# A change to a kernel

A Trainium2 kernel in raw Bass. Each change is traced through the code before it is run; then its result is given, and at the end why.

## The inputs

From the reference program:

~~~python
kernel_name = 'mk_gnn_resnorm_d4_gnn_r8_5d72dd'
~~~

The reference program's inputs, by name, type and shape:

~~~text
x: float32 [6250, 128]
src: int32 [106250]
dst: int32 [106250]
edge_attr_32: float32 [106250, 32]
edge_type_8: int32 [106250]
L0_gnn_coeffs_t: float32 [3]
L0_gnn_lin_weight: float32 [3, 128, 128]
L0_gnn_lin_bias: float32 [3, 128]
L0_gnn_att_src: float32 [3, 1, 4, 32]
L0_gnn_att_dst: float32 [3, 1, 4, 32]
L1_gnn_W1: float32 [160, 256]
L1_gnn_b1: float32 [256]
L1_gnn_g1: float32 [256]
L1_gnn_be1: float32 [256]
L1_gnn_W2: float32 [256, 128]
L1_gnn_b2: float32 [128]
L1_gnn_Wu: float32 [256, 128]
L1_gnn_bu: float32 [128]
L1_gnn_gu: float32 [128]
L1_gnn_beu: float32 [128]
L2_gnn_W: float32 [8, 128, 128]
L2_gnn_bias_term: float32 [8, 128]
L2_gnn_gate_weight: float32 [8, 128, 1]
L2_gnn_gate_bias: float32 [8, 1]
L2_gnn_loop_weight: float32 [128, 128]
L3_gnn_W: float32 [128, 128]
L3_gnn_att_src: float32 [1, 4, 32]
L3_gnn_att_dst: float32 [1, 4, 32]
L3_gnn_bias: float32 [128]
L3_gnn_gamma: float32 [128]
L3_gnn_beta: float32 [128]
~~~

## The kernel

This version passes the check below. Parts that the changes do not touch are left out, as marked.

~~~python
import concourse.bass as bass
from concourse import mybir
import numpy as np
from collections import namedtuple
from contextlib import ExitStack, contextmanager
F32 = mybir.dt.float32
I32 = mybir.dt.int32
ALU = mybir.AluOpType
ACT = mybir.ActivationFunctionType
AX = mybir.AxisListType
MAX_OVER_PARTITIONS = bass.bass_isa.ReduceOp.max
P = 128
F = 128
H = 4
C = F // H
HID = 2 * F
ED = 32
R = 8
T = 8
STACK = P // 32
GE = T * P
HOT_ON_ACT = 3
RING = 8
HALF = 4
# ... lines 25 to 30 stand in the diff
ONE, AS = F, F + 1
TAB = AS + 2 * H
SUMS = AS + H
EPS = 1e-5
SOFTMAX_EPS = 1e-16
SLOPE = 0.2
SPREAD = 20.0
BIG = 3.0e38
Shapes = namedtuple("Shapes", "N E NT NP NW NG NB NBATCH BN units")
Unit = namedtuple("Unit", "u first tiles after at")
def shapes_of(n, e):
    nb = 7
    nbatch = n // (P * nb) + 1
    nbatch += 1 - nbatch % 2
    nt = nbatch * nb
    ng = -(-e // (GE * HALF)) * HALF
    return Shapes(n, e, nt, nt * P, nt * P + P, ng, nb, nbatch, nb * P, units_of(n, e, nt, ng))
def units_of(n, e, nt, ng):
    sizes = []
    while nt - sum(sizes) > UNIT + 1:
        sizes.append(UNIT)
    left = nt - sum(sizes)
    sizes += [left - 2, 2] if left > 2 else [left]
    units, first, at = [], 0, -APART
    for u, m in enumerate(sizes):
        end = (first + m) * P
        after = ng - 1 if end >= n else min(ng - 1, -(-(end + SLACK) * e // (n * GE)) - 1)
        at = max(after, at + APART)
        units.append(Unit(u, first, m, after, at))
        first += m
    return tuple(units)
def least_bases(sh):
    need = np.zeros(sh.NG, np.float32)
    for unit in sh.units:
        need[unit.after + 1:] = (unit.first + unit.tiles) * P
    return need
def wait(eng, sem, value):
    if isinstance(value, int) and value <= 0:
        return
    eng.wait_ge(sem, value)
def uses_before(i, k):
    return (i - k) // 2
def uses_of(sh, k):
    return (sh.NBATCH + 1 - k) // 2
def sweep(eng, sh, stages):
    def at(n, parity):
        for fn, lag in stages:
            if not isinstance(n, int) or 0 <= n - lag < sh.NBATCH:
                fn(n - lag, (parity - lag) % 2)
    peeled = min(3, sh.NBATCH)
    for n in range(peeled):
        at(n, n % 2)
    if sh.NBATCH > peeled:
        with eng.Fori(1, (sh.NBATCH - 1) // 2) as j:
            for step in (1, 2):
                at(j * 2 + step, step % 2)
    if max(lag for _, lag in stages) == 1:
        at(sh.NBATCH, sh.NBATCH % 2)
class Net:
    def __init__(self, nc, ctx, sh, ins, out):
        self.nc, self.ctx, self.sh, self.ins, self.out = nc, ctx, sh, ins, out
        self.phases = 0
        def sb(name, shape, dt=F32):
            return ctx.enter_context(nc.sbuf_tensor(name, shape, dt))
        self.x = sb("x_nodes", [P, sh.NT, F])
        self.acc = sb("acc_t", [P, 2, sh.NW])
        self.den = self.acc[0:1 + H, 1, :]
        self.h_self = None
        self.src_i = sb("src_i", [P, sh.NG, T], I32)
        self.rel_i = sb("rel_i", [P, sh.NG, T], I32)
        self.reld = sb("reld_all", [P, sh.NG, T])
        self.adc = sb("adc", [P, sh.NT, 2 * H])
        self.att = sb("att", [P, sh.NT, 2 * H])
        self.degree = sb("degree", [P, sh.NT])
        self.ident = sb("ident", [P, P])
        self.iota_row = sb("iota_row", [P, P])
        self.iota_col = sb("iota_col", [P, 1])
        self.ones_row = sb("ones_row", [1, P])
        self.gat_w = [sb(f"gat_w{l}", [P, TAB]) for l in range(2)]
        self.gat_row = sb("gat_row", [P, 2, TAB])
# ... lines 111 to 123 left out
def phase(net, names, *rings):
# ... lines 125 to 134 left out
    with ExitStack() as ctx:
        def sb(name, shape, dt=F32):
            return ctx.enter_context(nc.sbuf_tensor(name + tag, shape, dt))
        def ps(name, shape):
            return ctx.enter_context(nc.psum_tensor(name + tag, shape, F32))
        scope = namedtuple("Scope", ["sb", "ps", "block"] + list(sems))
        with nc.Block() as block:
            yield scope(sb, ps, block, **sems)
# ... lines 143 to 153 left out
def norm_factors(nc, s, n, scale, shift, six, work):
# ... lines 155 to 176 left out
    dve.drain().then_inc(s.factors, 1)
def root(nc, s, n, scale, work):
    nc.scalar.wait_ge(s.variance, n)
    nc.scalar.activation(scale, work[:, 2, :], ACT.Sqrt).then_inc(s.rooted, 1)
    nc.scalar.wait_ge(s.factors, n)
# ... lines 182 to 195 left out
def first_tables(net):
    nc, sh, a = net.nc, net.sh, net.ins
# ... lines 198 to 201 left out
    with phase(net, names, ["x_in"], len(parts), ["stored"], TABS) as s:
# ... lines 203 to 230 left out
        px = [s.ps(f"px{k}", [P, UNIT, P]) for k in range(2)]
        ph = [s.ps(f"ph{k}", [P, UNIT, 2 * P]) for k in range(2)]
        pw = s.ps("pw", [P, 512])
        pb = s.ps("pb", [P, 512])
# ... lines 235 to 286 left out
        def _(pe):
# ... lines 288 to 293 left out
            def multiply(u):
                pe.wait_ge(s.xt_ready, u + 1)
                wait(pe, s.evacuated, u - 1)
                for t in range(parts[u].stop - parts[u].start):
                    end = nc.tensor.matmul(ph[u % 2][:, t, 0:TAB], xt[:, u % 2, t, :], net.gat_w[0][:, :], start=True, stop=True)
                end.then_inc(s.product, 1)
# ... lines 300 to 308 left out
            for u in range(max(len(parts), INNER_AT + 4)):
                if u < len(parts):
                    multiply(u)
# ... lines 312 to 322 left out
        def _(dve):
# ... lines 324 to 328 left out
            def evacuate(u):
# ... lines 330 to 401 left out
            for u in range(len(parts)):
                evacuate(u)
# ... lines 404 to 436 left out
    nc, sh = net.nc, net.sh
# ... lines 438 to 452 left out
def segment_max(net, keep_self):
    nc, sh, a = net.nc, net.sh, net.ins
    names = ["started", "loaded", "gathered", "spread_over", "head_done", "c_done", "sp_passed",
             "pool_passed", "dve_passed"]
    with phase(net, names) as s:
        idx = s.sb("idx", [P, T], I32)
        drow = s.sb("drow", [P, GE], I32)
        rows = s.sb("rows", [P, T, TAB])
# ... lines 461 to 466 left out
        p_as = s.ps("p_as", [P, GE])
# ... lines 468 to 482 left out
        def _(pool):
            def body():
                with pool.Fori(0, sh.NG) as g:
                    pool.wait_ge(s.loaded, (g + 1) * 32)
                    pool.sem_inc(s.pool_passed, 1)
                    for t in range(T):
                        pool.indirect_dma_start(
                            out=rows[:, t, :], out_offset=None, in_=net.gat_table[:, :],
# ... lines 491 to 494 left out
        def _(pe):
            def body():
                with pe.Fori(0, sh.NG) as g:
                    pe.wait_ge(s.gathered, (g + 1) * 16 * T)
                    for h in range(H):
                        wait(pe, s.head_done, g * H + h)
                        for t in range(T):
                            last = nc.tensor.matmul(p_as[:, t * P:(t + 1) * P], rows[:, t, AS + h:AS + h + 1].broadcast_to([P, P]),
# ... lines 503 to 539 left out
def run_units(sh, step, pieces):
    for fn, lag in pieces:
        for unit in sh.units:
            if unit.at + lag == step:
                fn(unit)
def drive(sh, stages, pieces):
    most = max([lag for _, lag in stages] + [lag for _, lag in pieces] + [0])
    for step in range(max(sh.NG, sh.units[-1].at + 1) + most):
        for stage, lag in stages:
            if 0 <= step - lag < sh.NG:
                stage(step - lag)
        run_units(sh, step, pieces)
def drive_units(sh, pieces):
    for unit in sh.units:
        for fn, _ in pieces:
# ... lines 555 to 604 left out
def gat_pass(net, layer):
    nc, sh, a = net.nc, net.sh, net.ins
    last = layer == 1
    names = ["always", "weights_in", "adc_stored", "w_done", "onehot", "turned_onehot", "adc_gathered", "logits", "weights_ready",
             "messages", "summed", "sums_copied", "sums_turned", "added", "index_in", "pool_passed", "sp_passed", "dve_passed", "act_passed", "pe_passed",
             "node_sums", "variance", "rooted", "factors", "inner_normed", "normed", "x_turned", "xt_ready", "node_product", "tab_done",
             "stored0", "stored1", "self_logits", "self_weights"]
    with phase(net, names, ["gathered"], RING, ["operands_in"], HALF) as s:
# ... lines 613 to 615 left out
        rows = s.sb("rows", [P, RING, T, TAB])
        hot = s.sb("hot", [P, HALF, T, P])
# ... lines 618 to 640 left out
        p_adc = [s.ps(f"p_adc{k}", [P, T, 64]) for k in range(2)]
        p_sum = s.ps("p_sum", [P, 512])
        p_turn = s.ps("p_turn", [P, 512])
        p_keep = s.ps("p_keep", [P, 4, P])
        p_weight = s.ps("p_weight", [P, 2, T, H])
        p_node = [s.ps(f"p_node{k}", [P, 512]) for k in range(2)]
# ... lines 647 to 657 left out
        def _(sp):
# ... lines 659 to 673 left out
            def load_slow(g):
# ... lines 675 to 677 left out
                sp.wait_ge(s.added, (g + 1) * sh.NT)
                sp.sem_inc(s.sp_passed, 1)
            sp.dma_start(net.adc_table[0:sh.NP, :].rearrange("(t p) c -> p t c", p=P), net.adc[:, :, :]).then_inc(s.adc_stored, 16)
            pieces = [(store_out if last else store_table, 9 + HALF)]
# ... lines 682 to 687 left out
            def fast():
                drive(sh, [(load, 0)], pieces)
            def slow():
                slow_visits(sp, sh, load_slow, None)
                drive_units(sh, pieces)
# ... lines 693 to 697 left out
        def _(pool):
            def gather(n):
                wait(pool, s.summed, n - RING + 1)
                for t in range(T):
                    pool.indirect_dma_start(
                        out=rows[:, n % RING, t, :], out_offset=None, in_=net.gat_table[:, :],
                        in_offset=bass.IndirectOffsetOnAxis(ap=net.src_i[:, n, t:t + 1], axis=0),
                    ).then_inc(s.gathered[n % RING], 16)
            def gather_slow(g):
                pool.wait_ge(s.index_in, (g + 1) * 48)
                pool.sem_inc(s.pool_passed, 1)
                for t in range(T):
                    pool.indirect_dma_start(
                        out=rows[:, 0, t, :], out_offset=None, in_=net.gat_table[:, :],
                        in_offset=bass.IndirectOffsetOnAxis(ap=idx[:, t:t + 1], axis=0),
                    ).then_inc(s.gathered[0], 16)
            def fast():
                drive(sh, [(gather, 0)], [])
# ... lines 716 to 719 left out
        def _(dve):
            def by_head(ap):
                return ap.rearrange("p t (h c) -> p t h c", c=C)
            def one_hot(n):
# ... lines 724 to 727 left out
                nc.vector.tensor_tensor(hot[:, half, :, :], tiled(net.reld[:, n, :], T, P), over_tiles(p_iota, T, P), ALU.is_equal).then_inc(s.onehot, 1)
# ... lines 729 to 743 left out
            def logits(n):
                dve.wait_ge(s.adc_gathered, n + 1)
                dve.wait_ge(s.gathered[n % RING], (n // RING + 1) * 16 * T)
                wait(dve, s.weights_ready, n - 1)
                leaky(n % 2, rows[:, n % RING, :, AS:AS + H])
            def weigh(n):
                dve.wait_ge(s.weights_ready, n + 1)
                hr = rows[:, n % RING, :, 0:F].rearrange("p t (h c) -> p t h c", c=C)
                wt = p_weight[:, n % 2, :, :].unsqueeze(3).broadcast_to([P, T, H, C])
                nc.vector.tensor_tensor(hr, hr, wt, ALU.mult).then_inc(s.messages, 1)
            def add(n):
                first = window(dve, net, n)
                dve.wait_ge(s.sums_turned, n + 1)
                part, dpart = net.acc[:, 0, bass.ds(first, P)], net.den[:, bass.ds(first, P)]
                nc.vector.tensor_tensor(part, part, p_turn[:, 0:P], ALU.add)
                nc.vector.tensor_tensor(dpart, dpart, p_turn[0:1 + H, P:2 * P], ALU.add)
                dve.drain().then_inc(s.added, 1)
# ... lines 761 to 790 left out
            def factors(unit):
                dve.wait_ge(s.rooted, (2 if last else 1) * unit.u + 1)
                refine(nc, scale, shift, work, unit.tiles)
                dve.drain().then_inc(s.factors, 1)
            def residual(unit):
# ... lines 796 to 807 left out
            def outer_factors(unit):
                dve.wait_ge(s.rooted, 2 * unit.u + 2)
                refine(nc, scale, shift, work, unit.tiles)
                dve.drain().then_inc(s.factors, 1)
            def evacuate(unit):
# ... lines 813 to 819 left out
            def slow_group(g):
# ... lines 821 to 823 left out
                nc.vector.tensor_copy(rows[:, 1, :, ONE], rows[:, 0, :, ONE])
            def slow_window(v, k):
# ... lines 826 to 828 left out
                nc.vector.tensor_tensor(hot[:, 0, :, :], tiled(reld[:, :], T, P), over_tiles(p_iota, T, P), ALU.is_equal)
# ... lines 830 to 835 left out
                leaky(0, rows[:, 0, :, AS:AS + H])
                dve.wait_ge(s.weights_ready, v + 1)
                hr = [rows[:, q, :, 0:F].rearrange("p t (h c) -> p t h c", c=C) for q in range(2)]
# ... lines 839 to 842 left out
                part, dpart = net.acc[:, 0, bass.ds(k * P, P)], net.den[:, bass.ds(k * P, P)]
                nc.vector.tensor_tensor(part, part, p_turn[:, 0:P], ALU.add)
                nc.vector.tensor_tensor(dpart, dpart, p_turn[0:1 + H, P:2 * P], ALU.add)
                dve.drain().then_inc(s.added, 1)
# ... lines 847 to 867 left out
            pieces = [(divide, 4), (factors, 5)]
            pieces += [(residual, 6), (outer_factors, 7)] if last else [(evacuate, 8)]
            def fast():
                drive(sh, [(logits, 1), (one_hot, 0), (weigh, 1), (add, 2)], pieces)
            def slow():
                slow_visits(dve, sh, slow_group, slow_window)
                drive_units(sh, pieces)
            pick(dve, net, fast, slow)
        @s.block.scalar
        def _(act):
            def weights(n):
# ... lines 879 to 882 left out
                nc.scalar.activation(rows[:, n % RING, :, AS:AS + H], zk, ACT.Exp)
                nc.scalar.activation(p_weight[:, k, :, :], zk, ACT.Exp).then_inc(s.weights_ready, 1)
            def copy_sums(n):
                act.wait_ge(s.summed, n + 1)
                wait(act, s.sums_turned, n - 1)
                nc.scalar.copy(sums[:, n % 2, :], p_sum[:, 0:SUMS]).then_inc(s.sums_copied, 1)
            def root(unit):
                act.wait_ge(s.variance, (2 if last else 1) * unit.u + 1)
                nc.scalar.activation(scale[:, 0:unit.tiles], work[:, 2, 0:unit.tiles], ACT.Sqrt).then_inc(s.rooted, 1)
            def inner_normalise(unit):
                act.wait_ge(s.factors, 2 * unit.u + 1)
# ... lines 894 to 899 left out
            def normalise(unit):
                act.wait_ge(s.factors, 2 * unit.u + 2 if last else unit.u + 1)
# ... lines 902 to 905 left out
            def copy_x(unit):
                act.wait_ge(s.x_turned, unit.u + 1)
                nc.scalar.copy(xt[:, 0:unit.tiles, :], pa[:, 0:unit.tiles, :]).then_inc(s.xt_ready, 1)
            def slow_window(v, k):
# ... lines 910 to 912 left out
                nc.scalar.activation(rows[:, 1, :, AS:AS + H], zk, ACT.Exp)
                nc.scalar.activation(p_weight[:, 0, :, :], zk, ACT.Exp).then_inc(s.weights_ready, 1)
                act.wait_ge(s.summed, v + 1)
                nc.scalar.copy(sums[:, 0, :], p_sum[:, 0:SUMS]).then_inc(s.sums_copied, 1)
            if last:
                act.wait_ge(s.self_logits, 1)
                nc.scalar.activation(e[:, :, :], e[:, :, :], ACT.Exp).then_inc(s.self_weights, 1)
                pieces = [(root, 4), (inner_normalise, 5), (outer_root, 6), (normalise, 7)]
            else:
                pieces = [(root, 4), (normalise, 5), (copy_x, 6)]
            def fast():
                drive(sh, [(weights, 1), (copy_sums, 1)], pieces)
            def slow():
                slow_visits(act, sh, None, slow_window)
                drive_units(sh, pieces)
            pick(act, net, fast, slow)
        @s.block.tensor
        def _(pe):
            def spread_adc(n):
                k, half = n % 2, n % HALF
                pe.wait_ge(s.turned_onehot, n + 1)
                pe.wait_ge(s.operands_in[half], (n // HALF + 1) * 32)
                wait(pe, s.logits, n - 1)
                for t in range(T):
                    end = nc.tensor.matmul(p_adc[k][:, t, 0:2 * H], hot_t[:, k, t * P:(t + 1) * P], adw[:, half, :], start=True, stop=True)
                end.then_inc(s.adc_gathered, 1)
            def add_up(n):
                pe.wait_ge(s.messages, n + 1)
                wait(pe, s.sums_copied, n)
                for t in range(T):
                    end = nc.tensor.matmul(p_sum[:, 0:SUMS], hot[:, n % HALF, t, :], rows[:, n % RING, t, 0:SUMS], start=(t == 0), stop=(t == T - 1))
                end.then_inc(s.summed, 1)
            def turn(n):
                pe.wait_ge(s.sums_copied, n + 1)
                wait(pe, s.added, n)
                nc.tensor.transpose(p_turn[:, 0:P], sums[:, n % 2, 0:F], net.ident[:, :])
                nc.tensor.transpose(p_turn[0:1 + H, P:2 * P], sums[:, n % 2, ONE:SUMS], net.ident[:, :]).then_inc(s.sums_turned, 1)
            def turn_sums(unit, fast):
                pe.wait_ge(s.added, all_added(unit, fast))
                wait(pe, s.normed if last else s.tab_done, unit.u)
                for t in range(unit.tiles):
                    cols = slice((unit.first + t) * P, (unit.first + t + 1) * P)
                    nc.tensor.transpose(pa[:, t, :], net.acc[:, 0, cols], net.ident[:, :])
                    end = nc.tensor.transpose(pd[:, t, 0:1 + H], net.den[:, cols], net.ident[0:1 + H, 0:1 + H])
                end.then_inc(s.node_sums, 1)
            def turn_x(unit):
                pe.wait_ge(s.normed, unit.u + 1)
                for t in range(unit.tiles):
                    end = nc.tensor.transpose(pa[:, t, :], net.x[:, unit.first + t, :], net.ident[:, :])
                end.then_inc(s.x_turned, 1)
            def multiply(unit):
                pe.wait_ge(s.xt_ready, unit.u + 1)
                for t in range(unit.tiles):
                    end = nc.tensor.matmul(ph[t // 2][:, t % 2, :], xt[:, t, :], w1x[:, :], start=True, stop=True)
                end.then_inc(s.node_product, 1)
            def slow_window(v, k):
                pe.wait_ge(s.turned_onehot, v + 1)
                for t in range(T):
                    end = nc.tensor.matmul(p_adc[0][:, t, 0:2 * H], hot_t[:, 0, t * P:(t + 1) * P], net.adc[:, bass.ds(k, 1), :].rearrange("p t h -> p (t h)"), start=True, stop=True)
                end.then_inc(s.adc_gathered, 1)
                pe.wait_ge(s.messages, v + 1)
                for t in range(T):
                    end = nc.tensor.matmul(p_sum[:, 0:SUMS], hot[:, 0, t, :], rows[:, 1, t, 0:SUMS], start=(t == 0), stop=(t == T - 1))
                end.then_inc(s.summed, 1)
                pe.wait_ge(s.sums_copied, v + 1)
                nc.tensor.transpose(p_turn[:, 0:P], sums[:, 0, 0:F], net.ident[:, :])
                nc.tensor.transpose(p_turn[0:1 + H, P:2 * P], sums[:, 0, ONE:SUMS], net.ident[:, :]).then_inc(s.sums_turned, 1)
            def pieces(fast):
                rest = [] if last else [(turn_x, 6), (multiply, 7)]
                return [(lambda unit: turn_sums(unit, fast), 3)] + rest
            def fast():
                drive(sh, [(turn, 2), (spread_adc, 0), (add_up, 1)], pieces(True))
            def slow():
                slow_visits(pe, sh, None, slow_window)
                drive_units(sh, pieces(False))
            pe.wait_ge(s.always, 1)
            if not last:
                pe.wait_ge(s.w_done, 1)
            pick(pe, net, fast, slow)
def rel_pass(net):
    nc, sh, a = net.nc, net.sh, net.ins
    names = ["always", "weights_in", "onehot", "summed", "added", "index_in", "pool_passed", "sp_passed", "dve_passed", "act_passed", "pe_passed",
             "x_turned", "xt_ready", "node_product", "variance", "rooted", "factors", "normed", "new_turned", "new_ready", "tab_product",
             "tab_done", "kept", "stored0", "stored1", "bound", "bound_all"]
    with phase(net, names, ["gathered"], RING) as s:
        idx = s.sb("idx", [P, T], I32)
        dsts = s.sb("dsts", [P, T], I32)
        reld = s.sb("reld", [P, T])
        rows = s.sb("rows", [P, RING, T, F])
        hot = s.sb("hot", [P, RING, T, P])
        lw = s.sb("lw", [P, F])
        six = s.sb("six", [P, UNIT, 6])
        work = s.sb("work", [P, 4, UNIT])
        scale = s.sb("scale", [P, UNIT])
        shift = s.sb("shift", [P, UNIT])
        xt = s.sb("xt", [P, UNIT, P])
        new_xt = s.sb("new_xt", [P, UNIT, P])
        tab = s.sb("tab", [P, 2, UNIT, TAB])
        most = s.sb("most", [P, 2 * H])
# ... lines 1012 to 1018 stand in the diff
        ph = [s.ps(f"ph{k}", [P, 2, 2 * P]) for k in range(2)]
        table = net.gat_table.rearrange("(t p) c -> p t c", p=P)
        stored = [s.stored0, s.stored1]
        @s.block.sync
        def _(sp):
            def load_slow(g):
                sp.dma_start(idx[:, :], net.rel_index[:, bass.ds(g, 1), :].rearrange("p g t -> p (g t)")).then_inc(s.index_in, 16)
                sp.dma_start(dsts[:, :], a["dst_cols"][bass.ds(g, 1), :, :].rearrange("g p t -> p (g t)")).then_inc(s.index_in, 16)
                sp.wait_ge(s.added, (g + 1) * sh.NT)
                sp.sem_inc(s.sp_passed, 1)
            def store(unit):
                sp.wait_ge(s.tab_done, unit.u + 1)
                sp.dma_start(table[:, tiles_of(unit), :], tab[:, unit.u % 2, 0:unit.tiles, :]).then_inc(stored[unit.u % 2], 16)
            sp.dma_start(lw[:, :], a["L2_gnn_loop_weight"]).then_inc(s.weights_in, 16)
            def fast():
                drive_units(sh, [(store, 0)])
            def slow():
                slow_visits(sp, sh, load_slow, None)
                drive_units(sh, [(store, 0)])
            pick(sp, net, fast, slow)
            for k in range(2):
                wait(sp, stored[k], 16 * len(sh.units[k::2]))
        @s.block.gpsimd
        def _(pool):
            def gather(n):
                wait(pool, s.summed, n - RING + 1)
                for t in range(T):
                    pool.indirect_dma_start(
                        out=rows[:, n % RING, t, :], out_offset=None, in_=net.rel_table[:, :],
                        in_offset=bass.IndirectOffsetOnAxis(ap=net.rel_i[:, n, t:t + 1], axis=0),
                    ).then_inc(s.gathered[n % RING], 16)
            def gather_slow(g):
                pool.wait_ge(s.index_in, (g + 1) * 32)
                pool.sem_inc(s.pool_passed, 1)
                for t in range(T):
                    pool.indirect_dma_start(
                        out=rows[:, 0, t, :], out_offset=None, in_=net.rel_table[:, :],
                        in_offset=bass.IndirectOffsetOnAxis(ap=idx[:, t:t + 1], axis=0),
                    ).then_inc(s.gathered[0], 16)
            def fast():
                drive(sh, [(gather, 0)], [])
            def slow():
                slow_visits(pool, sh, gather_slow, None)
            pick(pool, net, fast, slow)
            pool.wait_ge(s.bound, 1)
            nc.gpsimd.partition_all_reduce(most_all[:, :], most[:, :], P, MAX_OVER_PARTITIONS).then_inc(s.bound_all, 1)
        @s.block.vector
        def _(dve):
            def one_hot(n):
                wait(dve, s.summed, n - RING + 1)
                nc.vector.tensor_tensor(hot[:, n % RING, :, :], tiled(net.reld[:, n, :], T, P), over_tiles(p_iota[:, :], T, P), ALU.is_equal).then_inc(s.onehot, 1)
            def add(n):
# ... lines 1071 to 1077 stand in the diff
                dve.wait_ge(s.node_product, unit.u + 1)
                nc.vector.scalar_tensor_tensor(net.x[:, tiles, :], pu[:, 0:m, :], 0.0, net.x[:, tiles, :], ALU.max, ALU.add)
                nc.vector.memset(net.acc[:, 0, columns(unit)], 0.0)
                dve.drain()
                unit_moments(nc, six, net.x[:, tiles, :], m)
                dve.drain()
                variances(nc, six, work, m)
                dve.drain().then_inc(s.variance, 1)
            def factors(unit):
                dve.wait_ge(s.rooted, unit.u + 1)
                refine(nc, scale, shift, work, unit.tiles)
                dve.drain().then_inc(s.factors, 1)
            def evacuate(unit):
                m, k = unit.tiles, unit.u % 2
                dve.wait_ge(s.tab_product, unit.u + 1)
                wait(dve, stored[unit.u % 2], 16 * (unit.u // 2))
                wait(dve, s.kept, unit.u - 1)
                for t in range(0, m, 2):
                    some = slice(t, min(t + 2, m))
                    nc.vector.tensor_tensor(tab[:, k, some, :], ph[t // 2][:, 0:some.stop - t, 0:TAB], over_tiles(net.gat_row[:, 1, :], some.stop - t, TAB), ALU.add)
                dve.drain().then_inc(s.tab_done, 1)
                nc.vector.tensor_copy(net.att[:, tiles_of(unit), :], tab[:, k, 0:m, AS:TAB])
            def slow_group(g):
                dve.wait_ge(s.index_in, (g + 1) * 32)
                dve.wait_ge(s.gathered[0], (g + 1) * 16 * T)
                dve.sem_inc(s.dve_passed, 1)
            def slow_window(v, k):
                nc.vector.tensor_scalar(reld[:, :], dsts[:, :], net.slow_base[:, bass.ds(k, 1)], None, ALU.subtract)
                dve.drain()
                nc.vector.tensor_tensor(hot[:, 0, :, :], tiled(reld[:, :], T, P), over_tiles(p_iota[:, :], T, P), ALU.is_equal)
                dve.drain().then_inc(s.onehot, 1)
                dve.wait_ge(s.summed, v + 1)
                part = net.acc[:, 0, bass.ds(k * P, P)]
                nc.vector.tensor_tensor(part, part, p_sum[0][:, 0:P], ALU.add)
# ... lines 1112 to 1120 stand in the diff
            pick(dve, net, fast, slow)
            dve.drain()
            nc.vector.tensor_reduce(most[:, 0:H], net.att[:, :, 0:H].rearrange("p t h -> p h t"), AX.X, ALU.max)
            nc.vector.tensor_reduce(most[:, H:2 * H], net.att[:, :, 0:H].rearrange("p t h -> p h t"), AX.X, ALU.min)
            dve.drain()
            nc.vector.tensor_scalar(most[:, H:2 * H], most[:, H:2 * H], -1.0, None, ALU.mult)
            dve.drain().then_inc(s.bound, 1)
            nc.vector.tensor_copy(net.adc[:, :, 0:H], net.att[:, :, H:2 * H])
            dve.wait_ge(s.bound_all, 1)
            nc.vector.tensor_tensor(bounds[:, :, :], net.att[:, :, H:2 * H], over_tiles(most_all[:, 0:H], sh.NT, H), ALU.add)
            nc.vector.tensor_tensor(spread_all[:, 0:H], most_all[0:1, 0:H], most_all[0:1, H:2 * H], ALU.add)
            dve.drain()
            nc.vector.tensor_reduce(spread_all[:, H:H + 1], spread_all[:, 0:H], AX.X, ALU.max)
            dve.drain()
            nc.vector.tensor_scalar(net.narrow[:, :], spread_all[:, H:H + 1], SPREAD, None, ALU.is_le)
            nc.vector.scalar_tensor_tensor(net.adc[:, :, H:2 * H], bounds[:, :, :], SLOPE, bounds[:, :, :], ALU.mult, ALU.max)
            dve.drain()
        @s.block.scalar
        def _(act):
            def copy_x(unit):
                act.wait_ge(s.x_turned, unit.u + 1)
                wait(act, s.node_product, unit.u)
                nc.scalar.copy(xt[:, 0:unit.tiles, :], px[:, 0:unit.tiles, :]).then_inc(s.xt_ready, 1)
            def root(unit):
                act.wait_ge(s.variance, unit.u + 1)
                nc.scalar.activation(scale[:, 0:unit.tiles], work[:, 2, 0:unit.tiles], ACT.Sqrt).then_inc(s.rooted, 1)
            def normalise(unit):
                act.wait_ge(s.factors, unit.u + 1)
                for t in range(unit.tiles):
                    tile = net.x[:, unit.first + t, :]
                    end = nc.scalar.activation(tile, tile, ACT.Identity, scale=scale[:, t:t + 1], bias=shift[:, t:t + 1])
                end.then_inc(s.normed, 1)
            def copy_new(unit):
                act.wait_ge(s.new_turned, unit.u + 1)
                wait(act, s.tab_product, unit.u)
                nc.scalar.copy(new_xt[:, 0:unit.tiles, :], px[:, 0:unit.tiles, :]).then_inc(s.new_ready, 1)
# ... lines 1157 to 1163 stand in the diff
            def slow():
                drive_units(sh, pieces)
            pick(act, net, fast, slow)
        @s.block.tensor
        def _(pe):
# ... lines 1169 to 1177 stand in the diff
                for t in range(unit.tiles):
                    end = nc.tensor.transpose(px[:, t, :], net.x[:, unit.first + t, :], net.ident[:, :])
                end.then_inc(s.x_turned, 1)
            def multiply(unit, fast):
                pe.wait_ge(s.added, unit.after + 1 if fast else sh.NG * sh.NT)
                pe.wait_ge(s.xt_ready, unit.u + 1)
                wait(pe, s.variance, unit.u)
                for t in range(unit.tiles):
                    cols = slice((unit.first + t) * P, (unit.first + t + 1) * P)
                    nc.tensor.matmul(pu[:, t, :], net.acc[:, 0, cols], net.ident[:, :], start=True, stop=False)
                    end = nc.tensor.matmul(pu[:, t, :], xt[:, t, :], lw[:, :], start=False, stop=True)
                end.then_inc(s.node_product, 1)
            def turn_new(unit):
                pe.wait_ge(s.normed, unit.u + 1)
                for t in range(unit.tiles):
                    end = nc.tensor.transpose(px[:, t, :], net.x[:, unit.first + t, :], net.ident[:, :])
                end.then_inc(s.new_turned, 1)
            def tables(unit):
                pe.wait_ge(s.new_ready, unit.u + 1)
                wait(pe, s.tab_done, unit.u)
                for t in range(unit.tiles):
                    end = nc.tensor.matmul(ph[t // 2][:, t % 2, 0:TAB], new_xt[:, t, :], net.gat_w[1][:, :], start=True, stop=True)
                end.then_inc(s.tab_product, 1)
            def slow_window(v, k):
                pe.wait_ge(s.onehot, v + 1)
                for t in range(T):
# ... lines 1204 to 1210 stand in the diff
                slow_visits(pe, sh, None, slow_window)
                drive_units(sh, pieces(False))
            pe.wait_ge(s.always, 1)
            pe.wait_ge(s.weights_in, 16)
            pick(pe, net, fast, slow)
def mlp_pass(net):
    nc, sh, a = net.nc, net.sh, net.ins
    names = ["always", "weights_in", "onehot", "onehot_rest", "summed", "added", "edge_product", "pre", "deviation",
             "scaled", "hidden", "w1e_zero", "index_in", "pool_passed", "sp_passed", "dve_passed", "act_passed", "pe_passed"]
    with phase(net, names, ["gathered"], RING, ["operands_in"], HALF) as s:
        idx = s.sb("idx", [P, T], I32)
        dsts = s.sb("dsts", [P, T], I32)
        reld = s.sb("reld", [P, T])
        rows = s.sb("rows", [P, RING, T, HID])
        hot = s.sb("hot", [P, HALF, T, P])
        eat = s.sb("eat", [P, HALF, T // STACK, P])
        w1e = s.sb("w1e", [P, STACK, HID])
        w1em = s.sb("w1em", [P, 1])
        gamma = s.sb("gamma", [P, HID])
        beta = s.sb("beta", [P, HID])
        junk = s.sb("junk", [P, T, HID])
        stats = s.sb("stats", [P, RING, 2, T])
        eps = s.sb("eps", [P, 1])
        minus_iota = s.sb("minus_iota", [P, P])
        p_pre = [s.ps(f"p_pre{k}", [P, T // 2, HID]) for k in range(2)]
        p_sum = [s.ps(f"p_sum{k}", [P, 2, P]) for k in range(2)]
        p_affine = s.ps("p_affine", [P, 2, HID])
        p_iota = s.ps("p_iota", [P, P])
        by_dve = T - HOT_ON_ACT
        @s.block.sync
        def _(sp):
            def load(n):
                half = n % HALF
                wait(sp, s.edge_product, 2 * (n - HALF + 1))
                sp.dma_start(eat[:, half, :, :], a["edge_t"][n:n + 1, :, :, :].rearrange("g k h e -> k (g h) e")).then_inc(s.operands_in[half], 16)
            def load_slow(g):
                sp.dma_start(idx[:, :], a["src_cols"][bass.ds(g, 1), :, :].rearrange("g p t -> p (g t)")).then_inc(s.index_in, 16)
                sp.dma_start(dsts[:, :], a["dst_cols"][bass.ds(g, 1), :, :].rearrange("g p t -> p (g t)")).then_inc(s.index_in, 16)
                sp.dma_start(eat[:, 0, :, :], a["edge_t"][bass.ds(g, 1), :, :, :].rearrange("g k h e -> k (g h) e")).then_inc(s.index_in, 16)
                sp.wait_ge(s.added, (g + 1) * sh.NT)
                sp.sem_inc(s.sp_passed, 1)
            sp.wait_ge(s.w1e_zero, 1)
            for j in range(STACK):
                sp.dma_start(w1e[j * ED:(j + 1) * ED, j, :], a["L1_gnn_W1"][F:F + ED, :]).then_inc(s.weights_in, 16)
            sp.dma_start(gamma[:, :], a["L1_gnn_g1"].partition_broadcast(P)).then_inc(s.weights_in, 16)
            sp.dma_start(beta[:, :], a["L1_gnn_be1"].partition_broadcast(P)).then_inc(s.weights_in, 16)
            def fast():
                drive(sh, [(load, 0)], [])
            def slow():
                slow_visits(sp, sh, load_slow, None)
            pick(sp, net, fast, slow)
        @s.block.gpsimd
        def _(pool):
            def gather(n):
                wait(pool, s.summed, n - RING + 1)
                for t in range(T):
                    pool.indirect_dma_start(
                        out=rows[:, n % RING, t, :], out_offset=None, in_=net.mlp_table[:, :],
                        in_offset=bass.IndirectOffsetOnAxis(ap=net.src_i[:, n, t:t + 1], axis=0),
                    ).then_inc(s.gathered[n % RING], 16)
            def gather_slow(g):
                pool.wait_ge(s.index_in, (g + 1) * 48)
                pool.sem_inc(s.pool_passed, 1)
                for t in range(T):
                    pool.indirect_dma_start(
                        out=rows[:, 0, t, :], out_offset=None, in_=net.mlp_table[:, :],
                        in_offset=bass.IndirectOffsetOnAxis(ap=idx[:, t:t + 1], axis=0),
                    ).then_inc(s.gathered[0], 16)
            def fast():
                drive(sh, [(gather, 0)], [])
            def slow():
                slow_visits(pool, sh, gather_slow, None)
            pick(pool, net, fast, slow)
        @s.block.vector
        def _(dve):
            def one_hot(n):
                wait(dve, s.summed, n - HALF + 1)
                nc.vector.tensor_tensor(hot[:, n % HALF, 0:by_dve, :], tiled(net.reld[:, n, 0:by_dve], by_dve, P), over_tiles(p_iota[:, :], by_dve, P), ALU.is_equal).then_inc(s.onehot, 1)
            def add_product(slot, done):
                for half in range(2):
                    dve.wait_ge(s.edge_product, done + half + 1)
                    tt = slice(half * T // 2, (half + 1) * T // 2)
                    nc.vector.tensor_tensor(rows[:, slot, tt, :], rows[:, slot, tt, :], p_pre[half][:, :, :], ALU.add).then_inc(s.pre, 1)
            def affine(slot):
                nc.vector.reciprocal(stats[:, slot, 1, :], stats[:, slot, 0, :])
                dve.drain()
                for t in range(T):
                    nc.vector.scalar_tensor_tensor(rows[:, slot, t, :], rows[:, slot, t, :], stats[:, slot, 1, t:t + 1], p_affine[:, 0, :], ALU.mult, ALU.mult)
                dve.drain()
                nc.vector.tensor_tensor(rows[:, slot, :, :], rows[:, slot, :, :], over_tiles(p_affine[:, 1, :], T, HID), ALU.add).then_inc(s.scaled, 1)
            def pre(n):
                dve.wait_ge(s.gathered[n % RING], (n // RING + 1) * 16 * T)
                add_product(n % RING, 2 * n)
            def scale(n):
                dve.wait_ge(s.deviation, n + 1)
                affine(n % RING)
            def add(n):
                first = window(dve, net, n)
                dve.wait_ge(s.summed, n + 1)
                part = net.acc[:, :, bass.ds(first, P)]
                nc.vector.tensor_tensor(part, part, p_sum[n % 2][:, :, :], ALU.add)
                dve.drain().then_inc(s.added, 1)
# ... lines 1313 to 1318 left out
            def slow_window(v, k):
                nc.vector.tensor_scalar(reld[:, :], dsts[:, :], net.slow_base[:, bass.ds(k, 1)], None, ALU.subtract)
                dve.drain()
                nc.vector.tensor_tensor(hot[:, 0, :, :], tiled(reld[:, :], T, P), over_tiles(p_iota[:, :], T, P), ALU.is_equal)
                dve.drain().then_inc(s.onehot, 1)
                dve.wait_ge(s.summed, v + 1)
                part = net.acc[:, :, bass.ds(k * P, P)]
                nc.vector.tensor_tensor(part, part, p_sum[0][:, :, :], ALU.add)
                dve.drain().then_inc(s.added, 1)
# ... lines 1328 to 1345 left out
            def fast():
                drive(sh, [(one_hot, 0), (pre, 0), (add, 3), (scale, 1)], [])
# ... lines 1348 to 1351 left out
        def _(act):
            def squares(slot, done):
                for t in range(T):
                    if t % (T // 2) == 0:
                        act.wait_ge(s.pre, done + t // (T // 2) + 1)
                    nc.scalar.activation(junk[:, t, :], rows[:, slot, t, :], ACT.Square, accum_out=stats[:, slot, 0, t:t + 1])
                act.drain()
                nc.scalar.activation(stats[:, slot, 0, :], stats[:, slot, 0, :], ACT.Sqrt, scale=1.0 / HID, bias=eps[:, 0:1]).then_inc(s.deviation, 1)
            def square(n):
                wait(act, s.scaled, n - RING + 1)
                squares(n % RING, 2 * n)
            def one_hot(n):
                act.wait_ge(s.onehot, n + 1)
                half = n % HALF
                for t in range(by_dve, T):
                    nc.scalar.activation(hot[:, half, t, :], minus_iota[:, :], ACT.Abs, bias=net.reld[:, n, t:t + 1])
                act.drain()
                rest = hot[:, half, by_dve:T, :]
                nc.scalar.activation(rest, rest, ACT.Relu, scale=-1.0, bias=1.0).then_inc(s.onehot_rest, 1)
            def gelu(n):
                act.wait_ge(s.scaled, n + 1)
                nc.scalar.activation(rows[:, n % RING, :, :], rows[:, n % RING, :, :], ACT.Gelu).then_inc(s.hidden, 1)
            def slow_group(g):
# ... lines 1375 to 1377 left out
                nc.scalar.activation(rows[:, 0, :, :], rows[:, 0, :, :], ACT.Gelu).then_inc(s.hidden, 1)
            def fast():
                drive(sh, [(one_hot, 0), (square, 0), (gelu, 1)], [])
# ... lines 1381 to 1384 left out
        def _(pe):
# ... lines 1386 to 1394 left out
            def add_up(n):
# ... lines 1396 to 1398 left out
                wait(pe, s.added, n - 1)
                for b in range(2):
                    for t in range(T):
                        end = nc.tensor.matmul(p_sum[k][:, b, :], rows[:, n % RING, t, b * F:(b + 1) * F], hot[:, half, t, :], start=(t == 0), stop=(t == T - 1))
# ... lines 1403 to 1409 left out
            def slow_window(v, k):
                pe.wait_ge(s.onehot, v + 1)
                for b in range(2):
                    for t in range(T):
                        end = nc.tensor.matmul(p_sum[0][:, b, :], rows[:, 0, t, b * F:(b + 1) * F], hot[:, 0, t, :], start=(t == 0), stop=(t == T - 1))
                end.then_inc(s.summed, 1)
            def fast():
                drive(sh, [(edges, 0), (add_up, 2)], [])
# ... lines 1418 to 1421 left out
def mlp_finish(net):
    nc, sh, a = net.nc, net.sh, net.ins
    names = ["w_in", "w2_turned", "w2_copied", "w2u", "w2u_ready", "pool_passed", "x_staged", "x_turned", "sums_staged", "xt_ready", "product", "read",
             "variance", "rooted", "normed", "scaled", "activated", "factors", "act_passed"]
    with phase(net, names) as s:
# ... lines 1427 to 1440 left out
        px = [s.ps(f"px{k}", [P, 8, P]) for k in range(2)]
        pu = [s.ps(f"pu{k}", [P, 8, P]) for k in range(2)]
# ... lines 1443 to 1458 left out
        def _(act):
# ... lines 1460 to 1464 left out
            def normalise(i, k):
# ... lines 1466 to 1472 left out
            root(nc, s, 1, scale[:, :], work)
            sweep(act, sh, [(normalise, 0), (gelu, 1)])
            root(nc, s, 2, scale[:, :], work)
# ... lines 1476 to 1478 left out
        def _(pe):
            def multiply(i, k):
                pe.wait_ge(s.xt_ready, i + 1)
                pe.wait_ge(s.sums_staged, i + 1)
                wait(pe, s.read, i - 1)
                for t in range(nb):
                    nc.tensor.matmul(pu[k][:, t, :], xt[:, k, t, :], wu[:, 0, :], start=True, stop=False)
                    nc.tensor.matmul(pu[k][:, t, :], sums[:, k, 0, t, :], w2u[:, 0, :], start=False, stop=False)
                    last = nc.tensor.matmul(pu[k][:, t, :], sums[:, k, 1, t, :], w2u[:, 1, :], start=False, stop=True)
                last.then_inc(s.product, 1)
# ... lines 1489 to 1497 left out
            sweep(pe, sh, [(turn, 0), (multiply, 1)])
        @s.block.vector
        def _(dve):
# ... lines 1501 to 1517 left out
            def residual(i, k):
# ... lines 1519 to 1532 left out
            sweep(dve, sh, [(affine, 0), (residual, 1)])
# ... lines 1534 to 1538 left out
def rel_tables(net):
    nc, sh, a = net.nc, net.sh, net.ins
# ... lines 1541 to 1543 left out
    with phase(net, names) as s:
# ... lines 1545 to 1557 left out
        px = s.ps("px", [P, 8, P])
        ph = [s.ps(f"ph{k}", [P, R, F]) for k in range(2)]
        pg = [s.ps(f"pg{k}", [P, sh.NB, 64]) for k in range(2)]
# ... lines 1561 to 1592 left out
        def _(pe):
# ... lines 1594 to 1599 left out
            def multiply(i, k):
                pe.wait_ge(s.xt_ready, i + 1)
                wait(pe, s.gate_logits, i - 1)
                for t in range(sh.NB):
                    last = nc.tensor.matmul(pg[k][:, t, 0:R], xt[:, k, t, :], wg[:, :], start=True, stop=True)
                last.then_inc(s.gate_product, 1)
                for t in range(sh.NB):
                    j = bank(k, t)
                    wait(pe, s.read, i * sh.NB + t - 1)
                    for q in range(2):
                        four = slice(4 * q, 4 * q + 4)
                        out = ph[j][:, four, :].rearrange("p r f -> p (r f)")
                        last = nc.tensor.matmul(out, xt[:, k, t, :], w[:, four, :].rearrange("p r f -> p (r f)"), start=True, stop=True)
                    last.then_inc(s.product, 1)
# ... lines 1614 to 1616 left out
            sweep(pe, sh, [(turn, 0), (multiply, 1)])
# ... lines 1618 to 1663 left out
def build(nc, sh, ins, out, only=None):
# ... lines 1665 to 1709 left out
    sh = shapes_of(inputs["x"].shape[0], inputs["src"].shape[0])
# ... lines 1711 to 1724 left out
~~~

## The check

Each version is built for the chip and then run in the instruction-level simulator with its race detector on. The run must end, and the outputs must be finite and agree with the reference within bounds. A version can fail by a data race, a semaphore race, a deadlock, NaN or inf, wrong values, a read of memory that it has not written, or a refusal by the build. The simulator fills memory that was never written with NaN and refuses most reads of bytes that still belong to an earlier tile. The race detector takes semaphore waits and drains, with what follows from them, as order. Queue order serves between TensorE's matmuls and transposes, except in the row-tile case below; on another engine it does not order a compute instruction's write after an earlier compute instruction's read, whatever the distance. It also counts as data races, when nothing orders them, two engines on one PSUM bank and 32-partition quadrant, reads included; two matmuls from different row tiles of one tiling mode into one bank and quadrant; and two Pool instructions in which different Q7 cores both read or both write the same 16 partitions, the cores being counted from each operand's start partition. A wait on an engine's compute instruction covers its earlier compute instructions. Most reads of SBUF or PSUM bytes last written under another tensor's name are refused, padding included.

## Change 1, to the kernel above

~~~diff
--- before.py
+++ after.py
@@ -25,6 +25,7 @@
 UNIT = 4
 SLACK = 64
 TABS = 4
+SUMS_RING = 3
 INNER_AT = 2
 INDEX_AT = 7
 APART = 5
@@ -1012,7 +1013,7 @@
         most_all = s.sb("most_all", [P, 2 * H])
         spread_all = s.sb("spread_all", [1, H + 1])
         bounds = s.sb("bounds", [P, sh.NT, H])
-        p_sum = [s.ps(f"p_sum{k}", [P, 512]) for k in range(2)]
+        p_sum = [s.ps(f"p_sum{k}", [P, 512]) for k in range(SUMS_RING)]
         p_iota = s.ps("p_iota", [P, P])
         px = s.ps("px", [P, UNIT, P])
         pu = s.ps("pu", [P, UNIT, P])
@@ -1071,7 +1072,7 @@
                 first = window(dve, net, n)
                 dve.wait_ge(s.summed, n + 1)
                 part = net.acc[:, 0, bass.ds(first, P)]
-                nc.vector.tensor_tensor(part, part, p_sum[n % 2][:, 0:P], ALU.add)
+                nc.vector.tensor_tensor(part, part, p_sum[n % SUMS_RING][:, 0:P], ALU.add)
                 dve.drain().then_inc(s.added, 1)
             def residual(unit):
                 m, tiles = unit.tiles, tiles_of(unit)
@@ -1112,9 +1113,9 @@
                 dve.drain().then_inc(s.added, 1)
             nc.vector.tensor_copy(p_iota[:, :], net.iota_row[:, :])
             dve.drain().then_inc(s.always, 1)
-            pieces = [(residual, 7), (factors, 8), (evacuate, 11)]
+            pieces = [(residual, 5), (factors, 6), (evacuate, 9)]
             def fast():
-                drive(sh, [(one_hot, 0), (add, 4)], pieces)
+                drive(sh, [(one_hot, 0), (add, 2)], pieces)
             def slow():
                 slow_visits(dve, sh, slow_group, slow_window)
                 drive_units(sh, pieces)
@@ -1157,7 +1158,7 @@
             def keep(unit):
                 act.wait_ge(s.tab_done, unit.u + 1)
                 nc.scalar.copy(net.h_self[:, tiles_of(unit), :], tab[:, unit.u % 2, 0:unit.tiles, 0:F]).then_inc(s.kept, 1)
-            pieces = [(copy_x, 2), (root, 4), (normalise, 5), (copy_new, 6), (keep, 8)]
+            pieces = [(copy_x, 3), (root, 5), (normalise, 6), (copy_new, 7), (keep, 9)]
             act.wait_ge(s.always, 1)
             def fast():
                 drive(sh, [], pieces)
@@ -1169,9 +1170,9 @@
             def add_up(n):
                 pe.wait_ge(s.onehot, n + 1)
                 pe.wait_ge(s.gathered[n % RING], (n // RING + 1) * 16 * T)
-                wait(pe, s.added, n - 1)
+                wait(pe, s.added, n - SUMS_RING + 1)
                 for t in range(T):
-                    end = nc.tensor.matmul(p_sum[n % 2][:, 0:P], rows[:, n % RING, t, :], hot[:, n % RING, t, :], start=(t == 0), stop=(t == T - 1))
+                    end = nc.tensor.matmul(p_sum[n % SUMS_RING][:, 0:P], rows[:, n % RING, t, :], hot[:, n % RING, t, :], start=(t == 0), stop=(t == T - 1))
                 end.then_inc(s.summed, 1)
             def turn_x(unit):
                 wait(pe, s.new_ready, unit.u)
@@ -1204,7 +1205,7 @@
                     end = nc.tensor.matmul(p_sum[0][:, 0:P], rows[:, 0, t, :], hot[:, 0, t, :], start=(t == 0), stop=(t == T - 1))
                 end.then_inc(s.summed, 1)
             def pieces(fast):
-                return [(turn_x, 2), (lambda unit: multiply(unit, fast), 3), (turn_new, 6), (tables, 7)]
+                return [(turn_x, 3), (lambda unit: multiply(unit, fast), 4), (turn_new, 7), (tables, 8)]
             def fast():
                 drive(sh, [(add_up, 0)], pieces(True))
             def slow():
~~~

### Trace

1. The hunks, in order.
   - A constant `SUMS_RING = 3` is added.
   - `p_sum` in `rel_pass` grows from two to three PSUM tensors `[P, 512]`.
   - DVE `add` reads `p_sum[n % SUMS_RING]`.
   - DVE lags go from add 4, residual 7, factors 8, evacuate 11 to 2, 5, 6, 9.
   - ACT lags become copy_x 3, root 5, normalise 6, copy_new 7, keep 9.
   - PE `add_up` waits `added` at `n - SUMS_RING + 1` and writes `p_sum[n % SUMS_RING]`.
   - PE lags become turn_x 3, multiply 4, turn_new 7, tables 8.

2. PSUM space. The tensors are p_sum 3 × 2048 B, p_iota 512 B, px 2048 B, pu 2048 B and ph 2 × 2048 B. The plain sum is 6144 + 512 + 2048 + 2048 + 4096 = 14848 B of 16384 B. If every tensor takes whole banks, the count is 3 + 1 + 1 + 1 + 2 = 8. The Trainium skill gives 8 banks of 2 KiB per partition, so both counts fit. `gat_pass` prints p_adc 2, p_sum, p_turn, p_keep, p_weight and p_node 2, also eight tensors of at most one bank each. `phase` holds the allocations in an ExitStack, so they end with the phase. Adding a 2048 B tensor also shifts the later ones by exactly one bank, so no tensor's offset within its bank changes.

3. Is a sum bank overwritten before it is read? Group n uses bank n % 3, last used by n - 3. `wait(pe, s.added, n - SUMS_RING + 1)` gives nothing for n = 0, 1, 2, then `added` >= 1 for n = 3, which add(0) supplies. For n = 10 it is 8, met by add(7), which read bank 1, the bank 10 % 3 names. For n = NG - 1 it is NG - 3, met by add(NG - 4). The increment sits on `dve.drain().then_inc(s.added, 1)`, after the read. In the other direction, `add` holds `dve.wait_ge(s.summed, n + 1)`, and `summed` rises on the last matmul of group n. The bank is handed over in both directions, so no collision remains there.

4. Accumulation flags. Each group opens with `start=(t == 0)` in its own bank, and PE finishes group n before n + 1 begins. A third bank opens no second group in the same bank. All 128 columns are written before `[:, 0:P]` is read.

5. Can the main loop stall? DVE step s runs one_hot(s), then add(s - 2), then its pieces. PE step s runs add_up(s), needing one_hot(s), which means DVE has issued past step s - 1, and add(s - 3) from DVE step s - 1. DVE step s needs add_up(s - 2). At s = 2, add(0) needs add_up(0), which needs only one_hot(0). At s = 3, add_up(3) needs add(0), from DVE step 2. `one_hot` waits `summed` >= n - 7, met by add_up(n - 8), far behind. The stages alone form no cycle.

6. Pieces, at the tightest spacing, with unit u at A and unit u - 1 at A - 5.
   - PE A+3: turn_x(u) waits `new_ready` >= u, from copy_new(u-1) at ACT A+2, fed by turn_new(u-1) at PE A+2. tables(u-1) follows at the same PE step.
   - ACT A+3: copy_x(u) waits turn_x(u) and `node_product` >= u, given by multiply(u-1) at PE A-1.
   - PE A+4: multiply(u) waits `added` >= after + 1. Since after <= A, add(A) at DVE A+2 suffices. `variance` >= u comes from residual(u-1) at DVE A.
   - DVE A+4: evacuate(u-1) waits tables(u-1), PE A+3, which does not need DVE A+4.
   - ACT A+4: keep(u-1) waits that evacuate.
   - DVE A+5: residual(u) waits multiply(u), PE A+4. add_up(A+4) ahead of it needs one_hot(A+4) and add(A+1), both before DVE A+5.

   No wait so far points forward.

7. The second half of the same unit.
   - ACT A+5: root(u) waits `variance` from DVE A+5.
   - DVE A+6: factors(u) waits root(u).
   - ACT A+6: normalise(u) waits factors(u).
   - PE A+7: turn_new(u) waits `normed`. add_up(A+7) ahead of it needs one_hot(A+7), after factors(u), whose only remote need is ACT root.
   - ACT A+7: copy_new(u). PE A+8: turn_x(u+1), then tables(u), with `tab_done` >= u from DVE A+4.
   - DVE A+9: evacuate(u) waits tables(u), `stored` from store(u-2) and `kept` >= u - 1 from keep(u-2), at ACT A-1.

   Could add_up(A+8) need something behind tables(u)? It needs add(A+5) and one_hot(A+8), DVE A+7 and the head of A+8, ahead of evacuate(u). A gap wider than five moves the old unit's pieces earlier, so every producer stays behind its waiter. With a gap of six, keep(u-1) shares ACT step A+3 after copy_x(u), and neither feeds the other. The chain closes without a cycle.

8. Last trips. `drive` runs `max(sh.NG, sh.units[-1].at + 1) + most` steps. DVE has most = 9, so add(NG - 1) and the last evacuate both run. PE has 8 and ACT 9, each equal to its own largest lag. No piece is dropped.

9. Shared buffers under the new lags.
   - px: turn_x(u) waits copy_new(u-1), and turn_new(u) follows multiply(u)'s wait on `xt_ready`.
   - scale: root(u) writes it after normalise(u-1) read it. Queue order alone would not serve on ACT, but copy_new(u-1) stands between and waits `new_turned`, which rests on `normed` for u-1. That closes it.
   - pu waits `variance`, ph waits `tab_done`, tab waits `stored` and `kept`. Every one of these is a count of units, unaffected by lags.

10. The accumulator. Could an add after group `after` touch columns being read by multiply(u) or cleared by residual(u)? `least_bases` sets `need[unit.after + 1:]` to the unit's end, so the fast path's later windows start past it. The body of `window` and the picking of the path are left out. The adds up to `after` precede multiply by the `added` wait, and the memset follows `node_product`. Lag changes do not alter which columns a group may touch.

11. The slow path. `slow_window` keeps `p_sum[0]` on both engines, with `summed` v + 1 on DVE. `drive_units` ignores lag numbers and keeps the list order, which did not change. `one_hot`, `gather` and their ring of eight are untouched, and no semaphore gains a second incrementer.

12. Weighing. The riskiest new access is `p_sum[n % SUMS_RING]` written while older sums are being read; `wait(pe, s.added, n - SUMS_RING + 1)` closes it. The riskiest ordering is the shortened lags, and each wait in steps 6 and 7 meets an earlier producer. PSUM is full to the eighth bank but fits. The forecast is that the check should be passed.

Verdict before the run: it passes the check (chance of passing: 93 in 100).

### Result

The version passed the check. It also gave the right result on a Trainium2 chip.

## Why change 1 passed

A near version deadlocked:

~~~text
DeadlockException: Deadlock detected!
simulate(): machine quiescent with 46 timeline(s) still parked — deadlock:
  core 0 I-29880: parked on SemWait { wait: SyncWait { sync_type: semaphore, id: 121, ant_name: Some("tab_done_7"), wait_mode: sem_ge_imm, wait_value: Some(1), wait_reg: None }, receive_overhead_ns: 0 }
  core 0 I-30540: parked on SemWait { wait: SyncWait { sync_type: semaphore, id: 103, ant_name: Some("summed_7"), wait_mode: sem_ge_imm, wait_value: Some(16), wait_reg: None }, receive_overhead_ns: 8 }
[cut]
~~~

From that version to this one (the hunks that bear on the fault; 3 others are left out):

~~~diff
--- before.py
+++ after.py
@@ -26,4 +26,5 @@
 SLACK = 64
 TABS = 4
+SUMS_RING = 3
 INNER_AT = 2
 INDEX_AT = 7
@@ -1113,7 +1114,7 @@
             nc.vector.tensor_copy(p_iota[:, :], net.iota_row[:, :])
             dve.drain().then_inc(s.always, 1)
-            pieces = [(residual, 7), (factors, 8), (evacuate, 11)]
+            pieces = [(residual, 5), (factors, 6), (evacuate, 9)]
             def fast():
-                drive(sh, [(one_hot, 0), (add, 4)], pieces)
+                drive(sh, [(one_hot, 0), (add, 2)], pieces)
             def slow():
                 slow_visits(dve, sh, slow_group, slow_window)
@@ -1170,7 +1171,7 @@
                 pe.wait_ge(s.onehot, n + 1)
                 pe.wait_ge(s.gathered[n % RING], (n // RING + 1) * 16 * T)
-                wait(pe, s.added, n - 1)
+                wait(pe, s.added, n - SUMS_RING + 1)
                 for t in range(T):
-                    end = nc.tensor.matmul(p_sum[n % 2][:, 0:P], rows[:, n % RING, t, :], hot[:, n % RING, t, :], start=(t == 0), stop=(t == T - 1))
+                    end = nc.tensor.matmul(p_sum[n % SUMS_RING][:, 0:P], rows[:, n % RING, t, :], hot[:, n % RING, t, :], start=(t == 0), stop=(t == T - 1))
                 end.then_inc(s.summed, 1)
             def turn_x(unit):
@@ -1205,5 +1206,5 @@
                 end.then_inc(s.summed, 1)
             def pieces(fast):
-                return [(turn_x, 5), (lambda unit: multiply(unit, fast), 6), (turn_new, 9), (tables, 10)]
+                return [(turn_x, 3), (lambda unit: multiply(unit, fast), 4), (turn_new, 7), (tables, 8)]
             def fast():
                 drive(sh, [(add_up, 0)], pieces(True))
~~~

The easiest place to break is the distance between PE and DVE in `rel_pass`. PE runs `add_up` before its pieces, and DVE runs `add` before its pieces, so a DVE piece that waits on PE must not sit ahead of an `add` that PE needs for the awaited work or for anything queued ahead of it.

Take a unit with `unit.at` = A. Here `multiply` comes at PE step A+4, behind `add_up(A+4)`. Its `wait(pe, s.added, n - SUMS_RING + 1)` needs `add(A+1)`. With `(add, 2)` that runs at DVE step A+3, ahead of `residual` at A+5.

In the near version `multiply` came at PE step A+6, behind `add_up(A+6)`. There `wait(pe, s.added, n - 1)` needed `add(A+4)`, which `(add, 4)` put at DVE step A+8. `residual` at A+7 waits for `node_product` from that `multiply`, so the cycle is certain on the fast path while A+6 is below `sh.NG`.

The message fits. `tab_done` >= 1 is likely `store` of unit 0. `summed` >= 16 is likely `gather(23)`, which would put the stuck group at 15 and A at 9; the message names neither engine.

The rule comes from the code: waits and in-order issue in `drive`.

The trace in hindsight. The forecast was right. Steps 5, 6 and 7 decided it. Step 6 matched `residual(u)` at DVE A+5 with `multiply(u)` at PE A+4, and `add_up(A+4)` with `add(A+1)`; at the near version's lags the same waits closed the cycle. Step 7 did the same for `turn_new`, `tables` and `evacuate`.

No step that the forecast rests on is proved false. Step 5 leaves out one wait: `add_up(0)` needs not only `one_hot(0)` but also `gathered[0]`, which `gather(0)` supplies without waiting for PE, so the conclusion stands. Recounted: eight PSUM banks; for n = 10 a wait of 8, met by `add(7)`, bank 1; `most` of 9 on DVE and ACT and 8 on PE.

Step 10 rests on the omitted body of `window`, step 11 on the omitted `slow_visits`. The pass settles the PSUM space and whichever path the checked inputs took. Which path that was is not shown; it is likely the fast one, since the near version's cycle lies only there.

To carry over. When stage lags or ring depths change in engine programs unrolled in lockstep, add up for each cross-engine wait the step of its producer and everything queued ahead of it. Check above all that a piece waiting on the other engine does not precede the stage that engine's own earlier work needs.
